# A change to a kernel

A Trainium2 kernel in raw Bass. Each change is traced through the code before it is run; then its result is given, and at the end why.

## The inputs

From the reference program:

~~~python
kernel_name = 'mk_gnn_resnorm_d2_gnn_r16_06e600'
~~~

The reference program's inputs, by name, type and shape:

~~~text
x: float32 [3125, 128]
src: int32 [100000]
dst: int32 [100000]
L0_gnn_W_self1: float32 [128, 128]
L0_gnn_W_neigh1: float32 [128, 128]
L0_gnn_b1: float32 [128]
L0_gnn_W_self2: float32 [128, 128]
L0_gnn_W_neigh2: float32 [128, 128]
L0_gnn_b2: float32 [128]
L1_gnn_W_pre0: float32 [256, 128]
L1_gnn_b_pre0: float32 [128]
L1_gnn_W_post0: float32 [1664, 128]
L1_gnn_b_post0: float32 [128]
L1_gnn_W_lin0: float32 [128, 128]
L1_gnn_b_lin0: float32 [128]
L1_gnn_ln_w0: float32 [128]
L1_gnn_ln_b0: float32 [128]
L1_gnn_W_pre1: float32 [256, 128]
L1_gnn_b_pre1: float32 [128]
L1_gnn_W_post1: float32 [1664, 128]
L1_gnn_b_post1: float32 [128]
L1_gnn_W_lin1: float32 [128, 128]
L1_gnn_b_lin1: float32 [128]
L1_gnn_ln_w1: float32 [128]
L1_gnn_ln_b1: float32 [128]
~~~

## The kernel

This version passes the check below. Parts that the changes do not touch are left out, as marked.

~~~python
import concourse.bass as bass
from concourse import mybir
from contextlib import ExitStack
import itertools
F32 = mybir.dt.float32
I32 = mybir.dt.int32
BF16 = mybir.dt.bfloat16
F16 = mybir.dt.float16
ALU = mybir.AluOpType
ACT = mybir.ActivationFunctionType
AX = mybir.AxisListType
P = 128
F = 128
N = 3125
E = 100000
NB = 125
NT = N // NB
WIN = 7
STEPS = 784
# ... lines 20 to 25 left out
NG = 5
GT = NT // NG
BATCHES = [range(0, 18), range(18, NT)]
BIG = 3.0e38
# ... lines 30 to 37 left out
WT = 2
CODES = NT * SLICE
# ... lines 40 to 69 left out
RING = 3
# ... lines 71 to 77 left out
FIRST_USE, LAST_USE = {}, {}
# ... lines 79 to 81 left out
        LAST_USE[part_of(_s, _a)] = _s
# ... lines 83 to 126 left out
TURNED_IN = [[] for _ in range(NSLOT)]
for _k in range(NBATCH):
    TURNED_IN[max(ROW_SLOT[_k * BATCH] - 1, 0)].append(_k)
# ... lines 130 to 135 stand in the diff
ITEM_BASE = {d: 1 + NG * sum(ITEMS[c] for c in DENSE[:i]) for i, d in enumerate(DENSE)}
EVAC = {"sage0": 1, "sage1": 1, "pre0": 0, "pre1": 0}
EVAC_BASE = {d: 1 + NG * sum(EVAC[c] for c in DENSE[:i]) for i, d in enumerate(DENSE)}
# ... lines 139 to 142 left out
W_SAGE, W_PRE, W_LIN, W_POST = [0, 2], [4, 6], [8, 9], [10, 10]
W_X = 23
NW = 26
V_B, V_BPRE, V_BPOST, V_BLIN, V_LNW, V_LNB = [0, 1], [2, 7], [3, 8], [4, 9], [5, 10], [6, 11]
# ... lines 147 to 150 left out
def gnn_kernel(nc, x, src, dst, w_self1, w_neigh1, b1, w_self2, w_neigh2, b2,
# ... lines 152 to 154 left out
    with ctx:
        def sb(name, shape, dt=F32):
            return ctx.enter_context(nc.sbuf_tensor(name, shape, dt))
        def sem(name):
            return ctx.enter_context(nc.semaphore(name))
# ... lines 160 to 171 left out
        spill = nc.dram_tensor("spill", [P, NT * 2 * F], F32).ap()
        X = sb("X", [P, NT, F])
# ... lines 174 to 180 stand in the diff
        EXT = big[:, 0:NT * 2 * F].rearrange("p (a f) -> p a f", f=2 * F)
        A = sb("A", [P, 2, NT, P], BF16)
        S = sb("S", [P, RING * 4 * PART * P], BF16)
        pick = S[:].rearrange("p (r b a d) -> p r b a d", r=RING, b=4, a=PART)
# ... lines 185 to 187 left out
        rowsf = scanned[:]
        rows = rowsf[:, 0:2 * WIN * F].rearrange("p (w s f) -> p w s f", w=2, s=WIN)
        histf = rowsf[:, 2 * WIN * F:2 * WIN * 3 * F]
# ... lines 191 to 205 left out
        weights = sb("weights", [P, NW, F])
        vectors = sb("vectors", [P, NV, F])
        ident = sb("ident", [P, P])
# ... lines 209 to 212 left out
        lanem = sb("lanem", [P, P])
# ... lines 214 to 217 left out
        tiny = sb("tiny", [P, 48])
        slices = sb("slices", [P, 4 * COLS])
        stats = sb("stats", [P, 2, GT, 2])
        icol = sb("icol", [P, 5, NT], I32)
        fixI = sb("fixI", [P, 2], I32)
# ... lines 223 to 232 stand in the diff
        hot_s = histf[:, 0:PT * P].bitcast(BF16).rearrange("p (h c t) -> p h c t", h=2, t=PT)
        o = PT * P
        plain_s = histf[:, o:o + PT * P].bitcast(BF16).rearrange("p (h c t) -> p h c t", h=2, t=PT)
        o += PT * P
        hot_c = histf[:, o:o + PT * CODES].bitcast(BF16).rearrange("p (h t c) -> p h t c", h=2, c=CODES)
# ... lines 238 to 248 left out
        slice_base = rowsf[:, o:o + NT * PER_BLOCK]
        o += NT * PER_BLOCK
        iota_s = rowsf[:, o:o + P * PT // 2].bitcast(F16).rearrange("p (c t) -> p c t", t=PT)
        o += P * PT // 2
        upper = rowsf[:, o:o + P]
# ... lines 254 to 260 stand in the diff
        ints1 = hf.bitcast(I32)[:, WIDE + 8:2 * WIDE + 8]
        kposI = hf.bitcast(I32)[:, 2 * WIDE + 8:2 * WIDE + STEPS + 8]
# ... lines 263 to 310 left out
        (NODE, CNT, CHUNK, LE, LT, HAS, DEGC, RDEG, LOGD, AMP, ATT, M0, M1, M2, LOG1, RSTD) = \
# ... lines 312 to 315 left out
        run_count, carried, lane_whole = (tiny[:, i:i + 1] for i in (42, 43, 44))
# ... lines 317 to 319 left out
        at = [cf[:, i * STEPS:(i + 1) * STEPS] for i in range(4)] + \
            [yf[:, i * STEPS:(i + 1) * STEPS] for i in range(4)] + \
            [stdf[:, i * STEPS:(i + 1) * STEPS] for i in range(4)]
# ... lines 323 to 330 stand in the diff
        turn = ps[:, 5:7]
        turnf = turn.rearrange("p a b -> p (a b)")
        turn_u = ps[:, 7]
# ... lines 334 to 339 stand in the diff
        dst_in = sem("dst_in")
# ... lines 341 to 345 left out
        dve_chain = sem("dve_chain")
        small_mm = sem("small_mm")
        pe_go = sem("pe_go")
# ... lines 349 to 372 left out
        a_in = [sem("a_in0"), sem("a_in1")]
        parts_ready = sem("parts_ready")
        squares_ready = sem("squares_ready")
        first_casts = sem("first_casts")
        summed = sem("summed")
        sums_out = sem("sums_out")
        rest_consts = sem("rest_consts")
# ... lines 380 to 412 left out
                    self.staged = sem(name + "staged")
# ... lines 414 to 435 left out
        dense_in = sem("dense_in")
# ... lines 437 to 448 left out
        x1_ready = sem("x1_ready")
        h_ready = sem("h_ready")
        rows_ready = sem("rows_ready")
        turned = sem("turned")
        copied = sem("copied")
        product = sem("product")
        evac = sem("evac")
# ... lines 456 to 459 left out
        def flagged(eng):
            eng.wait_ge(flag_ready, 1)
            return eng.value_load(flagI[0:1, 0:1], min_val=0, max_val=1)
# ... lines 463 to 467 left out
        block = ctx.enter_context(nc.Block())
        @block.sync
        def _(sp):
# ... lines 471 to 511 left out
            def store_history(r):
                z = general
                sp.wait_ge(z.start, r + 1)
                with sp.Fori(0, NIT) as it:
                    for w in range(2):
                        sp.wait_ge(z.scan_ops, it * (4 * WIN) + (SCAN0 + 2 * WIN * (2 * NIT * r + w + 1)))
                        sp.dma_start(hist_general[:, bass.ds((it * 2 + w) * (WIN * 2 * F), WIN * 2 * F)],
                                     histf[:, w * WIN * 2 * F:(w + 1) * WIN * 2 * F]).then_inc(z.stored[w], 16)
            def load_part(l, n):
                g, q = n // NPART, n % NPART
                r = (l * NPARTS + n) % RING
                if l * NPARTS + n >= RING:
                    free = l * NSLOT + LAST_USE[n - RING] if n >= RING else \
                        (l - 1) * NSLOT + LAST_USE[NPARTS + n - RING]
                    sp.wait_ge(lifted, free + 1)
                blocks = GROUPS[g]
                sp.dma_start(pick[:, r, 0:len(blocks)].rearrange("p b a d -> p b (a d)"),
                             picks_v[:, blocks[0]:blocks[-1] + 1, q * PART * P:(q + 1) * PART * P])\
                    .then_inc(pick_in[r], 16)
# ... lines 531 to 537 stand in the diff
                    for i in SCANNED[s]:
                        if i % BATCH < BATCH - 1:
# ... lines 540 to 546 left out
            def general_sums(g):
                with sp.If(flagged(sp)):
                    if g < 2:
                        sp.wait_ge(table_ready, g + 1)
                        sp.dma_start(by_block(tables[0]), (X, H)[g][:]).then_inc(table_in, 16)
                    else:
                        sp.wait_ge(reload_ask, g - 1)
                        sp.dma_start(idx, saved_idx).then_inc(reloaded, 16)
                        sp.dma_start(neg, saved_neg).then_inc(reloaded, 16)
                        store_history(EXTREME_RUN[g - 2])
                        sp.wait_ge(spill_ready, g - 1)
                        sp.dma_start(spill, EXT.rearrange("p a f -> p (a f)")).then_inc(spilled, 16)
                    store_history(SUM_RUN[g])
                    if g > 1:
# ... lines 561 to 566 stand in the diff
            sp.dma_start(rest_lists[0:P * LIST].rearrange("(p k) a -> p (k a)", p=P), r_bits[:, 0:LIST])\
# ... lines 568 to 574 stand in the diff
                    fill(l)
                    at = W_POST[1]
                    sp.dma_start(weights[:, at, :], w_post1[0:F, :]).then_inc(post1_in, 16)
                    for j in range(3):
                        sp.dma_start(weights[:, at + 1 + j:at + 11 + j:3, :],
                                     w_post1[(1 + 4 * j) * F:(5 + 4 * j) * F, :]
                                     .rearrange("(a p) f -> p a f", p=P)).then_inc(post1_in, 16)
# ... lines 582 to 587 stand in the diff
                                 Y[:, g * GT:(g + 1) * GT]).then_inc(table_done, 16)
                if l == 1:
                    sp.wait_ge(xh_ready, 1)
                    sp.dma_start(x_plus_h, X[:].rearrange("p a f -> p (a f)")).then_inc(xh_out, 16)
# ... lines 592 to 595 left out
            sp.dma_start(H[:].rearrange("p a f -> p (a f)"), x_plus_h).then_inc(xh_in, 16)
            for g in range(NG):
                sp.wait_ge(out_ready, g + 1)
                sp.dma_start(out[g * GT * NB:(g + 1) * GT * NB, :].rearrange("(b p) f -> p b f", p=NB),
                             Y[0:NB, g * GT:(g + 1) * GT, :]).then_inc(out_stored, 16)
            sp.wait_ge(out_stored, 16 * NG)
        @block.scalar
        def _(act):
# ... lines 604 to 615 left out
            at = W_POST[0]
# ... lines 617 to 654 left out
            def take_sums(k, b, bank, width):
                act.wait_ge(summed, b + (NT * k + 3))
                if width == F:
                    nc.scalar.activation(msf[:, bass.ds(b * F, F)], acc[:, bank, 0:F], ACT.Copy,
                                         scale=RDEG[:, bass.ds(b, 1)]).then_inc(sums_out, 1)
                else:
                    nc.scalar.copy(msf[:, bass.ds(b * F, F)], acc[:, bank, 0:F])
                    nc.scalar.copy(msf[:, bass.ds(b * F + NT * F, F)], acc[:, bank, F:2 * F])\
                        .then_inc(sums_out, 1)
            def finish_part(b, slot, q):
# ... lines 665 to 668 left out
                nc.scalar.activation(piece, piece, ACT.Abs, bias=half_down, scale=1.0).then_inc(counts_made, 1)
# ... lines 670 to 676 left out
            def make_block(b, slot, first=False):
                act.wait_ge(summed, b + 1)
                act.wait_ge(a_stored[slot], (b - slot) * 16 + 16)
                for j in range(PIECES):
                    act.wait_ge(tallied, b * PIECES + (j + 3))
                    nc.scalar.activation(A[:, slot, :, j * STEP * SLICE:(j + 1) * STEP * SLICE],
                                         acc[:, (slot + j) % 2, 0:STEP * CODES].rearrange("p (d a) -> p a d", a=NT),
                                         ACT.Abs, bias=half_up, scale=1.0).then_inc(counted, 1)
                    if not first:
                        for q in FINISH_AT.get(j, ()):
                            finish_part(b - 1, 1 - slot, q)
                if not first:
                    take_sums(0, b - 1, 2 + 1 - slot, F)
# ... lines 690 to 707 stand in the diff
            def lhs_copies(d, g):
                n = ITEMS[d]
                for q in range(n):
                    act.wait_ge(turned, g * n + (ITEM_BASE[d] + q))
                    act.wait_ge(product, g * n + (ITEM_BASE[d] + max(q - 1, 0)))
                    nc.scalar.copy(lhs[:, q % 2, :], turnf[:, 0:GT * P]).then_inc(copied, 1)
# ... lines 714 to 724 stand in the diff
                    act.wait_ge(rows_ready, NG * l + g + 1)
                    nc.scalar.copy(XS[0:NB, at, 0, 0:F], Y[0:NB, at])
                    nc.scalar.activation(STD[:, at], Y[:, at], ACT.Square).then_inc(first_casts, 1)
                    act.wait_ge(first_casts, 2 * (NG * l + g) + 1)
                    nc.scalar.copy(XS[0:NB, at, 0, F:2 * F], STD[0:NB, at]).then_inc(first_casts, 1)
            def squares_of(z, g, r):
                with act.Fori(0, NIT) as it:
                    for w in range(2):
                        act.wait_ge(z.landed[w], it * (16 * WIN) + 16 * WIN * (NIT * r + 1))
                        act.wait_ge(z.scan_ops, it * (4 * WIN) + (SCAN0 + 2 * WIN * (2 * NIT * r + w - 1)))
# ... lines 735 to 757 left out
            def general_sums(g):
                with act.If(flagged(act)):
                    squares_of(general, g, SUM_RUN[g])
                    if g > 1:
                        act.wait_ge(general.sums_in, g - 1)
                        if g == 2:
                            act.sem_inc(general.part_copied, 1)
                        with act.Fori(0, NT) as b:
                            operands_of(general, g - 2, b)
                            deviation_of(general, g - 2, b)
                            turned_of(general, g - 2, b)
# ... lines 769 to 774 left out
            def main_scan(l):
# ... lines 776 to 780 left out
                for s in range(NSLOT):
                    for batch in TURNED_IN[s]:
                        negate(l, batch)
                    if 0 < s <= len(FOLDS):
                        at = W_POST[l] + 4 * (s - 1)
# ... lines 786 to 805 left out
            def post(l):
                for g in range(NG):
                    root(first_root(l, g))
                    act.wait_ge(scales_ready, NG * l + g + 1)
                    for t in range(GT):
                        y = tile(Y[:], g * GT + t)
                        nc.scalar.activation(y, y, ACT.Identity, bias=shifts[:, t:t + 1],
                                             scale=scales[:, t:t + 1]).then_inc(normed, 1)
# ... lines 814 to 825 left out
            take_sums(0, NT - 1, 2, F)
            for w in range(2):
                act.wait_ge(a_stored[w], 16 * (1 + 2 * ((NT + 1 - w) // 2)))
# ... lines 829 to 843 stand in the diff
                post(l)
        @block.gpsimd
        def _(pool):
            nc.gpsimd.memset(ident[:], 0.0).then_inc(pool_chain, 1)
# ... lines 848 to 851 left out
            nc.gpsimd.iota(sliceI, pattern=[[P, COLS]], base=0, channel_multiplier=1).then_inc(consts, 1)
            nc.gpsimd.iota(nodeI, pattern=[[NB, NT]], base=0, channel_multiplier=1).then_inc(consts, 1)
            nc.gpsimd.iota(kposI, pattern=[[1, STEPS]], base=0, channel_multiplier=0).then_inc(consts, 1)
            nc.gpsimd.iota(jcodeI, pattern=[[1, CODES]], base=0, channel_multiplier=0).then_inc(consts, 1)
# ... lines 856 to 859 left out
            nc.gpsimd.affine_select(out=ident[:], in_=ident[:], compare_op=ALU.not_equal, fill=1.0,
                                    base=0, pattern=[[-1, P]], channel_multiplier=1).then_inc(consts, 1)
            nc.gpsimd.affine_select(out=shift, in_=shift, compare_op=ALU.not_equal, fill=1.0,
                                    base=1, pattern=[[-1, P]], channel_multiplier=1).then_inc(consts, 1)
            nc.gpsimd.affine_select(out=wrap, in_=wrap, compare_op=ALU.not_equal, fill=1.0,
                                    base=-(NB - 1), pattern=[[P, P]], channel_multiplier=1)\
                .then_inc(consts, 1)
            nc.gpsimd.affine_select(out=limit[:], in_=limit[:], compare_op=ALU.not_equal, fill=200.0,
                                    base=-NB, pattern=[[0, 1]], channel_multiplier=1).then_inc(pool_chain, 1)
            pool.wait_ge(pool_chain, 5)
            nc.gpsimd.affine_select(out=limit[:], in_=limit[:], compare_op=ALU.not_equal, fill=200.0,
                                    base=-NB - 1, pattern=[[0, 1]], channel_multiplier=1).then_inc(consts, 1)
# ... lines 872 to 895 left out
            nc.gpsimd.affine_select(out=upper, in_=upper, compare_op=ALU.is_ge, fill=0.0,
                                    base=0, pattern=[[1, P]], channel_multiplier=-1).then_inc(upper_made, 1)
# ... lines 898 to 945 left out
            def general_sums(g):
                with pool.If(flagged(pool)):
                    if g < 2:
                        pool.wait_ge(table_in, 16 * (g + 1))
                    else:
# ... lines 951 to 956 stand in the diff
            nc.gpsimd.memset(r_wrap, 0.0).then_inc(pool_chain, 1)
            pool.wait_ge(pool_chain, 7)
            nc.gpsimd.affine_select(out=r_shift, in_=r_shift, compare_op=ALU.not_equal, fill=1.0,
                                    base=1, pattern=[[-1, P]], channel_multiplier=1).then_inc(rest_consts, 1)
            nc.gpsimd.affine_select(out=r_wrap, in_=r_wrap, compare_op=ALU.not_equal, fill=1.0,
                                    base=-(NB - 1), pattern=[[P, P]], channel_multiplier=1)\
                .then_inc(rest_consts, 1)
            pool.wait_ge(rest_out, 16)
            for b in range(NT):
                nc.gpsimd.indirect_dma_start(
                    out=restI[:, b:b + 1], out_offset=None, in_=rest_rows,
                    in_offset=bass.IndirectOffsetOnAxis(ap=lastI[:, b:b + 1], axis=0)).then_inc(rest_in, 16)
            pool.wait_ge(lists_out, 32)
            for i in range(3):
# ... lines 971 to 977 stand in the diff
                general_sums(2 + l)
        @block.tensor
        def _(pe):
            pe.sem_inc(product, 1)
            pe.sem_inc(tallied, 2)
            pe.sem_inc(summed, 2)
            pe.sem_inc(ext_product, PRE)
            pe.wait_ge(consts, 10)
            pe.wait_ge(pe_go, 1)
            nc.tensor.matmul(acc[:, 0, 0:NS], ones[0:1, :], sampF, start=True, stop=True).then_inc(small_mm, 1)
            def add_block(k, b, bank, slot, width, a0, a1):
                if a0 == 0:
                    pe.wait_ge(sums_out, b + (NT * k + 1))
                for a in range(a0, a1):
                    for c in range(3):
                        m = nc.tensor.matmul(acc[:, bank, 0:width], A[0:NB, slot, a, :], XS[0:NB, a, c, 0:width],
                                             start=a == 0 and c == 0, stop=a == NT - 1 and c == 2)
                if a1 == NT:
                    m.then_inc(summed, 1)
# ... lines 997 to 1006 left out
            def make_block(b, slot, first=False):
                for j in range(PIECES):
# ... lines 1009 to 1011 left out
                    for t in range(PT):
                        at = t // WT * CODES
# ... lines 1014 to 1024 left out
            pe.wait_ge(pe_go, 2)
            nc.tensor.matmul(turn_u[:, 0:NT], shift, LE, start=True, stop=False)
            nc.tensor.matmul(turn_u[:, 1:NT], wrap, LE[:, 0:NT - 1], start=False, stop=True)\
                .then_inc(small_mm, 1)
            pe.wait_ge(pe_go, 3)
            nc.tensor.matmul(turn_u[:, 0:1], ones[0:NB], tiny[0:NB, 0:1], start=True, stop=True)
            nc.tensor.matmul(turn_u[:, 1:2], ones[:], tiny[:, 1:2], start=True, stop=True)
            nc.tensor.matmul(turn_u[:, 2:3], ones[:], run_count, start=True, stop=True)\
                .then_inc(small_mm, 1)
            pe.wait_ge(parts_ready, 1)
# ... lines 1035 to 1038 left out
            add_block(0, NT - 1, 2, 0, F, 0, NT)
            pe.wait_ge(pe_go, 4)
            nc.tensor.matmul(acc[:, 3, 0:P], tiny[:, 4:5].to_broadcast([P, P]), ident[:],
                             start=True, stop=True)
            pe.wait_ge(upper_made, 2)
# ... lines 1044 to 1058 stand in the diff
                for h in range(2):
                    t = nc.tensor.transpose(turn[:, h, 0:P], tail[:, h * F:(h + 1) * F], ident[:])
# ... lines 1061 to 1115 left out
            def main_scan(l):
# ... lines 1117 to 1123 left out
                def piece(b, a):
                    if b == 0 and a % GT == 0:
                        pe.wait_ge(squares_ready, NG * l + a // GT + 1)
                    if a == 0:
                        pe.wait_ge(a_in[b % 2], 16 * (b // 2 + 1 + (k - 1) * ((NT + 1 - b % 2) // 2)))
                    add_block(k, b, b % 2, b % 2, 2 * F, a, a + 1)
                def fold_blocks(i):
                    at = W_POST[l] + 4 * i
                    return [weights[:, at + q, :] if at + q < W_POST[l] + 13 else vectors[:, V_BPOST[l], :]
                            for q in range(FOLDS[i])]
                def fold(s):
                    n = len(FOLDS) * l
                    if s == FOLD_SLOT + 1:
                        pe.wait_ge(pe_go, 6 + l)
                        nc.tensor.matmul(acc[:, 3, 0:3 * F], operandsT[:, 2], three(W_X), start=True, stop=True)\
                            .then_inc(fold_product, 1)
                    if 0 < s <= len(FOLDS):
                        pe.wait_ge(fold_copied, n + s)
                        if s > 1:
                            pe.wait_ge(folded, n + s - 1)
                        for q in range(FOLDS[s - 1]):
                            m = nc.tensor.matmul(acc[:, 3, q * F:(q + 1) * F], operandsT[:, q],
# ... lines 1146 to 1191 left out
            def general_sums(g):
                with pe.If(flagged(pe)):
                    if g > 1:
                        carries(general, EXTREME_RUN[g - 2], SCAN0 + 4 * WIN * NIT * (EXTREME_RUN[g - 2] + 1))
                    carries(general, SUM_RUN[g], SCAN0 + 4 * WIN * NIT * (SUM_RUN[g] + 1))
                    if g == 2:
                        pe.sem_inc(general.part_turned, 1)
                        pe.sem_inc(general.part_product, 1)
                    if g > 1:
                        with pe.Fori(0, NT) as b:
                            turn_operands(general, g - 2, b)
                            use_all_operands(g - 2, b)
            def dense_pre(l, d, source, gate):
                def turn_group(g):
                    pe.wait_ge(copied, ITEM_BASE[d] + g)
                    pe.wait_ge(gate, g + 1)
                    for t in range(GT):
                        m = nc.tensor.transpose(pre_turn[:, t * P:(t + 1) * P],
                                                source[:, (g * GT + t) * F:(g * GT + t + 1) * F], ident[:])
                    m.then_inc(turned, 1)
                pe.wait_ge(evac, EVAC_BASE[d])
                if l == 1:
                    pe.wait_ge(scales_ready, NG)
                turn_group(0)
                for g in range(NG):
                    if g + 1 < NG:
                        turn_group(g + 1)
                    pe.wait_ge(copied, ITEM_BASE[d] + g + 1)
                    if g > 1:
                        pe.wait_ge(rows_ready, NG * l + g - 1)
                    for t in range(GT):
# ... lines 1223 to 1237 stand in the diff
                        m.then_inc(turned, 1)
                        pe.wait_ge(copied, g * n + (ITEM_BASE[d] + q + 1))
                        if q == 0:
                            pe.wait_ge(evac, g * EVAC[d] + EVAC_BASE[d])
                        c0, c1, first, final = at[q]
                        for t in range(GT):
                            m = nc.tensor.matmul(acc[:, t, c0:c1], lhs[:, q % 2, t * P:(t + 1) * P],
# ... lines 1245 to 1266 stand in the diff
                general_sums(2 + l)
                post(l)
        @block.vector
        def _(dve):
            v = nc.vector
            chain = [0]
            link_sem = [dve_chain]
            general_links = [0]
            def link(ins):
                chain[0] += 1
                ins.then_inc(link_sem[0], 1)
                dve.wait_ge(link_sem[0], chain[0])
            def over_f(t):
                return t.unsqueeze(2).to_broadcast([P, NT, F])
            def over_n(i, n=NT):
                return vectors[:, i, :].unsqueeze(1).to_broadcast([P, n, F])
# ... lines 1283 to 1542 left out
            def tiles(t, g):
                return t.rearrange("p a f -> p (a f)")[:, bass.ds(g * (GT * F), GT * F)]\
                    .rearrange("p (a f) -> p a f", f=F)
# ... lines 1546 to 1629 left out
            def general_sums(g):
# ... lines 1631 to 1633 left out
                with dve.If(flagged(dve)):
# ... lines 1635 to 1654 left out
                    dve.wait_ge(general.ext_in[0], 16 * NT * (SUM_RUN[g] + 1))
                    link(v.tensor_copy(MEAN, EXT[:, :, 0:F]))
# ... lines 1657 to 1662 stand in the diff
                        if g == 2:
                            dve.sem_inc(general.partial, 1)
                        dve.sem_inc(general.sums_in, 1)
                        with dve.Fori(0, NT) as b:
# ... lines 1667 to 1671 left out
            def evacuate(d, step):
                n, m = ITEMS[d], EVAC[d]
                if d == "sage0":
                    dve.sem_inc(dense_in, 1)
                for g in range(NG):
# ... lines 1677 to 1683 stand in the diff
                link(v.tensor_scalar(r_open, neg, -1.0, None, ALU.is_lt))
                link(v.tensor_copy(r_rest, later))
                link(v.tensor_tensor_scan(r_place, ones[:, 0:1].to_broadcast([P, STEPS]), r_rest, 0.0,
# ... lines 1687 to 1696 left out
                own_end, lane_at, passed, end0, end1, end2, base = (tiny[:, i:i + 1] for i in range(8, 15))
# ... lines 1698 to 1721 left out
                for i in range(10):
# ... lines 1723 to 1725 left out
                    link(v.copy_predicated(other[:, 0:STEPS - by], r_bits[:, by:STEPS], now[:, by:STEPS]))
# ... lines 1727 to 1732 stand in the diff
                left = base
                for block, end in zip(drawn[1:], (end1, end2)):
                    link(v.tensor_tensor(left, end, lane_at, ALU.subtract))
# ... lines 1736 to 1754 left out
                link(v.tensor_scalar(kfirst, kfirst, lane_at, -1.0, ALU.add, ALU.add))
                link(v.tensor_copy(fixI[:, 1:2], kfirst))
                dve.wait_ge(rest_in, 16 * NT)
# ... lines 1758 to 1766 stand in the diff
                link(v.tensor_scalar(restI, CNT, float(ZERO_ROW), None, ALU.add))
            def moments_of_group(mark, need):
                for t in range(GT):
                    mark(v.bn_stats(bn[:, GT + t, :], staged[:, 1, t, :]))
                need()
                for t in range(GT):
                    mark(v.bn_aggr(stats[:, 1, t, :], bn[:, GT + t, :]))
            def mark(ins):
                chain[0] += 1
                ins.then_inc(dve_chain, 1)
                return chain[0]
            def need(k=None):
                dve.wait_ge(dve_chain, chain[0] if k is None else k)
# ... lines 1780 to 1793 left out
            def hidden(g):
                h = tiles(H[:], g)
                link(v.tensor_tensor(h, acc[:, :, 0:F], over_n(V_B[0], GT), ALU.add))
                dve.sem_inc(evac, 1)
# ... lines 1798 to 1826 stand in the diff
                cols = len(GROUPS[g]) * NB
                bank = SELECT_BANKS[n % 2]
                dve.wait_ge(selected, n + 1)
                if i == 0:
                    v.tensor_copy(top[:, :, 0:cols], ps[:, bank:bank + 2, 0:cols]).then_inc(topped, 1)
# ... lines 1832 to 1917 left out
            def post(l):
# ... lines 1919 to 1978 left out
                def result(g0, asked, mark, need):
                    normalise(tiles(Y[:], g0), 1, asked, mark, need)
                    dve.sem_inc(out_ready, 1)
# ... lines 1982 to 2003 left out
                if l == 1:
                    result(NG - 1, second_root(NG - 1), mark, need)
            dve.sem_inc(main.partial, 1)
            for l, inp in ((0, X), (1, H)):
                d = f"pre{l}"
# ... lines 2009 to 2015 stand in the diff
                split_rows(l, 1)
                main_scan(l)
                general_sums(2 + l)
# ... lines 2019 to 2025 left out
def kernel(**inputs):
# ... lines 2027 to 2031 left out
    for name in _INS:
        a = np.ascontiguousarray(inputs[name])
        arrays[f"in_{name}"] = a
        args.append(nc.dram_tensor(f"in_{name}", a.shape, mybir.dt.from_np(a.dtype), kind="ExternalInput").ap())
# ... lines 2036 to 2038 left out
~~~

## The check

Each version is built for the chip and then run in the instruction-level simulator with its race detector on. The run must end, and the outputs must be finite and agree with the reference within bounds. A version can fail by a data race, a semaphore race, a deadlock, NaN or inf, wrong values, a read of memory that it has not written, or a refusal by the build. The simulator fills memory that was never written with NaN and refuses most reads of bytes that still belong to an earlier tile. The race detector takes semaphore waits and drains, with what follows from them, as order. Queue order serves between TensorE's matmuls and transposes, except in the row-tile case below; on another engine it does not order a compute instruction's write after an earlier compute instruction's read, whatever the distance. It also counts as data races, when nothing orders them, two engines on one PSUM bank and 32-partition quadrant, reads included; two matmuls from different row tiles of one tiling mode into one bank and quadrant; and two Pool instructions in which different Q7 cores both read or both write the same 16 partitions, the cores being counted from each operand's start partition. A wait on an engine's compute instruction covers its earlier compute instructions. Most reads of SBUF or PSUM bytes last written under another tensor's name are refused, padding included.

## Change 1, to the kernel above

~~~diff
--- before.py
+++ after.py
@@ -130,6 +130,22 @@
     assert _k < LANES_RING or ROW_SLOT[(_k - LANES_RING + 1) * BATCH] <= max(ROW_SLOT[_k * BATCH] - 1, 0)
 def ring_uses(r, n):
     return (n - r + LANES_RING - 1) // LANES_RING
+H_TURN = {3: 0, 9: 1, 12: 2, 18: 3, 22: 4}
+MEAN_TURN = {5: 0, 10: 1, 15: 2, 20: 3, NT - 1: 4}
+MEAN_USE = {6: 0, 11: 1, 16: 2, 21: 3, NT - 1: 4}
+X1_TURN = {16: 0, 17: 1, 19: 2, 23: 3, NT - 1: 4}
+X1_USE = {17: 0, 18: 1, 20: 2, NT - 2: 3, NT - 1: 4}
+ROOT_AT = {10: 0, 12: 1, 17: 2, 22: 3, NT - 1: 4}
+REST_AT = 15
+assert all(b > g * GT + GT - 1 or g == NG - 1 for b, g in MEAN_TURN.items())
+def turns_behind(b):
+    return [(kind, at[b]) for kind, at in (("h", H_TURN), ("mean", MEAN_TURN), ("x1", X1_TURN)) if b in at]
+def uses_behind(b):
+    return [(kind, at[b]) for kind, at in (("mean", MEAN_USE), ("x1", X1_USE)) if b in at]
+TURN_NO = {u: n for n, u in enumerate(itertools.chain.from_iterable(turns_behind(b) for b in range(NT)))}
+USES = list(itertools.chain.from_iterable(uses_behind(b) for b in range(NT)))
+USED = {u: sum(2 if kind == "mean" else 1 for kind, _ in USES[:n + 1]) for n, u in enumerate(USES)}
+assert len(TURN_NO) == 3 * NG and len(USES) == 2 * NG
 SUM, EXTREME = 0, 1
 DENSE = ["sage0", "sage1", "pre0", "pre1"]
 ITEMS = {"sage0": 2, "sage1": 2, "pre0": 1, "pre1": 1}
@@ -174,7 +190,8 @@
         H = sb("H", [P, NT, F])
         C = sb("C", [P, NT, F])
         Y = sb("Y", [P, NT, F])
-        MS = sb("MS", [P, 2, NT, F])
+        sums_t = sb("sums_t", [P, (2 * NT + 1) * F])
+        MS = sums_t[:, 0:2 * NT * F].rearrange("p (m a f) -> p m a f", m=2, f=F)
         MEAN, STD = MS[:, 0], MS[:, 1]
         big = sb("big", [P, NT * 3 * F])
         XS = big[:].bitcast(BF16).rearrange("p (a c f) -> p a c f", c=3, f=2 * F)
@@ -223,10 +240,11 @@
         flagI = sb("flagI", [1, 1], I32)
         lhs = rowsf[:, 0:2 * GT * P].rearrange("p (a b) -> p a b", a=2)
         lhs_ext = rowsf[:, 0:3 * 2 * P].rearrange("p (a b) -> p a b", a=3)
-        staged = rowsf[:, 9 * P:9 * P + 2 * GT * F].rearrange("p (s t f) -> p s t f", s=2, f=F)
-        o = 9 * P + 2 * GT * F
+        o = 2 * GT * P
+        staged = rowsf[:, o:o + 2 * GT * F].rearrange("p (s t f) -> p s t f", s=2, f=F)
+        o += 2 * GT * F
         bn = rowsf[:, o:o + 2 * GT * 6].rearrange("p (t c) -> p t c", c=6)
-        squares = MS[:].rearrange("p m a f -> p (m a f)")[:, 0:2 * WIN * F]\
+        squares = sums_t[:, 0:2 * WIN * F]\
             .rearrange("p (w s f) -> p w s f", w=2, s=WIN)
         keep = A[:].rearrange("p s a d -> p (s a d)").bitcast(F32)[:, 0:STEPS]
         PT = STEP * WT
@@ -254,7 +272,7 @@
         o += P
         assert o <= 2 * WIN * F
         hf, cf, yf = (t[:].rearrange("p a b -> p (a b)") for t in (H, C, Y))
-        msf = MS[:].rearrange("p m a f -> p (m a f)")
+        msf = sums_t[:, 0:2 * NT * F]
         stdf = STD.rearrange("p a f -> p (a f)")
         WIDE = HALO + STEPS
         dstI = hf.bitcast(I32)[:, 0:WIDE + 1]
@@ -323,8 +341,9 @@
         (r_k, r_open, r_rest, r_place, r_count, r_head, r_load) = at[0:7]
         r_kI, r_int0, r_int1, r_bits, r_mask = (t.bitcast(I32) for t in at[7:12])
         drawn = [t.bitcast(I32)[:, 0:LANE] for t in (r_load, r_open, r_head)]
-        r_shift = histf[:, 0:P]
-        r_wrap = histf[:, P:2 * P]
+        r_shift = rowsf[:, 2 * WIN * 2 * F:2 * WIN * 2 * F + P]
+        r_wrap = rowsf[:, 2 * WIN * 2 * F + P:2 * WIN * 2 * F + 2 * P]
+        assert 4 * GT * P + 2 * GT * 6 <= 2 * WIN * 2 * F
         extreme_low = (H, X)
         ps = ctx.enter_context(nc.psum_tensor("ps", [P, 8, 512], F32))
         acc = ps[:, 0:5]
@@ -334,6 +353,11 @@
         pre_turn = ps[:, 0:2].rearrange("p a b -> p (a b)")
         pre_out = [ps[:, 2 + 3 * i:4 + 3 * i].rearrange("p a (h c) -> p (a h) c", c=F)[:, 0:GT] for i in range(2)]
         x_turned = C
+        h_turned, mean_turned = lhs[:, 0], lhs[:, 1]
+        early_turn = ps[:, 4:6].rearrange("p a b -> p (a b)")
+        early_out = ps[:, 2:4].rearrange("p a (h c) -> p (a h) c", c=F)[:, 0:GT]
+        early_rows = ps[:, 6:8].rearrange("p a (h c) -> p (a h) c", c=F)[:, 0:GT]
+        turn_r = ps[:, 7, 2 * P:4 * P]
         consts = sem("consts")
         pool_chain = sem("pool_chain")
         x_in = sem("x_in")
@@ -531,7 +555,8 @@
             def main_scan(l):
                 loads = {}
                 for n in range(NPARTS):
-                    loads.setdefault(0 if n < RING else LAST_USE[n - RING] + 2, []).append(n)
+                    if n >= RING:
+                        loads.setdefault(LAST_USE[n - RING] + 2, []).append(n)
                 for s in range(NSLOT):
                     for n in loads.get(s, ()):
                         load_part(l, n)
@@ -561,6 +586,7 @@
                         sp.wait_ge(unspill_ready, g - 1)
                         sp.dma_start(EXT.rearrange("p a f -> p (a f)"), spill).then_inc(spilled, 16)
             general_sums(0)
+            general_sums(1)
             sp.wait_ge(rest_ready, 1)
             sp.dma_start(rest_rows.rearrange("(p k) a -> p (k a)", p=P), r_kI).then_inc(rest_out, 16)
             sp.wait_ge(rest_ready, 2)
@@ -568,7 +594,6 @@
                 .then_inc(lists_out, 16)
             sp.dma_start(rest_lists[P * LIST:].rearrange("(p k) a -> p (k a)", p=P), r_bits[:, 0:4])\
                 .then_inc(lists_out, 16)
-            general_sums(1)
             for l in range(2):
                 if l == 1:
                     sp.wait_ge(ext_product, NT + PRE)
@@ -582,6 +607,8 @@
                 else:
                     sp.wait_ge(rows_ready, 1)
                     fill(l)
+                for n in range(RING):
+                    load_part(l, n)
                 for g in range(NG):
                     sp.wait_ge(rows_ready, NG * l + g + 1)
                     sp.dma_start(by_block(tables[1 + l])[:, g * GT:(g + 1) * GT],
@@ -690,18 +717,6 @@
             def load_block(b, slot):
                 act.dma_start(A[:, slot].rearrange("p a d -> p (a d)"),
                               counts_v[:, bass.ds(b, 1), :].rearrange("p b q -> p (b q)")).then_inc(a_in[slot], 16)
-            def sums(k, width):
-                act.wait_ge(parts_ready, k + 1)
-                load_block(0, 0)
-                load_block(1, 1)
-                with act.Fori(0, NT // 2 - 1) as i:
-                    for s in range(2):
-                        take_sums(k, i * 2 + s, s, width)
-                        load_block(i * 2 + (s + 2), s)
-                take_sums(k, NT - 3, 0, width)
-                load_block(NT - 1, 0)
-                take_sums(k, NT - 2, 1, width)
-                take_sums(k, NT - 1, 0, width)
             def root(group):
                 act.wait_ge(root_ask, group + 1)
                 nc.scalar.activation(M2[:, 0:GT], M1[:, 0:GT], ACT.Sqrt).then_inc(root_did, 1)
@@ -714,11 +729,41 @@
             def dense(d):
                 with act.Fori(0, NG) as g:
                     lhs_copies(d, g)
+            def copy_x_turned(g, source):
+                nc.scalar.copy(x_turned[:, g * GT:(g + 1) * GT].rearrange("p a f -> p (a f)"),
+                               source[:, 0:GT * P]).then_inc(copied, 1)
             def dense_pre(d):
                 for g in range(NG):
                     act.wait_ge(turned, ITEM_BASE[d] + g)
-                    nc.scalar.copy(x_turned[:, g * GT:(g + 1) * GT].rearrange("p a f -> p (a f)"),
-                                   pre_turn[:, 0:GT * P]).then_inc(copied, 1)
+                    copy_x_turned(g, pre_turn)
+            def copy_turned(kind, g):
+                base = ITEM_BASE["sage1"]
+                act.wait_ge(turned, base + TURN_NO[kind, g])
+                if kind == "x1":
+                    copy_x_turned(g, early_turn)
+                else:
+                    if g > 0:
+                        act.wait_ge(product, base + USED["mean", g - 1])
+                    nc.scalar.copy(h_turned if kind == "h" else mean_turned, early_turn[:, 0:GT * P])\
+                        .then_inc(copied, 1)
+            def second_sums():
+                act.wait_ge(parts_ready, 2)
+                general_means = flagged(act)
+                load_block(0, 0)
+                load_block(1, 1)
+                for b in range(NT):
+                    act.wait_ge(summed, b + (NT + 3))
+                    at = general_means * ((2 * NT - b) * F) + b * F
+                    nc.scalar.activation(sums_t[:, bass.ds(at, F)], acc[:, b % 2, 0:F], ACT.Copy,
+                                         scale=RDEG[:, b:b + 1]).then_inc(sums_out, 1)
+                    if b + 2 < NT:
+                        load_block(b + 2, b % 2)
+                    for kind, g in turns_behind(b):
+                        if kind == "x1" and b in ROOT_AT and b == NT - 1:
+                            root(ROOT_AT[b])
+                        copy_turned(kind, g)
+                    if b in ROOT_AT and b < NT - 1:
+                        root(ROOT_AT[b])
             def cast_rows(l):
                 for g in range(NG):
                     at = slice(g * GT, (g + 1) * GT)
@@ -829,15 +874,11 @@
             act.sem_inc(main.part_copied, 1)
             general_sums(0)
             dense("sage0")
-            sums(1, F)
             general_sums(1)
-            lhs_copies("sage1", 0)
-            with act.Fori(1, NG) as g:
-                lhs_copies("sage1", g)
-                root(g - 1)
-            root(NG - 1)
+            second_sums()
             for l in range(2):
-                dense_pre(f"pre{l}")
+                if l == 1:
+                    dense_pre("pre1")
                 cast_rows(l)
                 main_scan(l)
                 general_sums(2 + l)
@@ -951,6 +992,7 @@
                         gather_all(EXTREME_RUN[g - 2], tables[g - 1])
                     gather_all(SUM_RUN[g], tables[max(g - 1, 0)])
             general_sums(0)
+            general_sums(1)
             pool.wait_ge(found, 5)
             nc.gpsimd.iota(r_kI, pattern=[[1, STEPS]], base=0, channel_multiplier=0).then_inc(rest_consts, 1)
             nc.gpsimd.memset(r_shift, 0.0).then_inc(pool_chain, 1)
@@ -971,7 +1013,6 @@
                 nc.gpsimd.indirect_dma_start(
                     out=drawn[i], out_offset=None, in_=rest_lists,
                     in_offset=bass.IndirectOffsetOnAxis(ap=laneI[:, i:i + 1], axis=0)).then_inc(lanes_in, 16)
-            general_sums(1)
             for l in range(2):
                 pool.wait_ge(table_done, 16 * NG * (1 + l))
                 gather_rest(l)
@@ -1044,15 +1085,6 @@
             nc.tensor.matmul(acc[:, 3, P:2 * P], run_count.to_broadcast([P, P]), upper,
                              start=True, stop=True).then_inc(small_mm, 1)
             pe.wait_ge(weights_in, 16 * 24)
-            def sums(k, width):
-                pe.wait_ge(parts_ready, k + 1)
-                def block(b, s):
-                    pe.wait_ge(a_in[s], (b - s) * 8 + 16 * (1 + (k - 1) * ((NT + 1 - s) // 2)))
-                    add_block(k, b, s, s, width, 0, NT)
-                with pe.Fori(0, NT // 2) as i:
-                    block(i * 2, 0)
-                    block(i * 2 + 1, 1)
-                block(NT - 1, 0)
             def carries(z, g, scanned_all):
                 pe.wait_ge(z.scan_ops, scanned_all)
                 tail = lanes[:, ((g + 1) * NBATCH - 1) % LANES_RING, BATCH - 1] if z is main else hist[:, 1, WIN - 1]
@@ -1223,15 +1255,12 @@
                         m = nc.tensor.matmul(pre_out[g % 2][:, t, :], x_turned[:, g * GT + t, :],
                                              weights[:, W_PRE[l] + 1, :], start=True, stop=True)
                     m.then_inc(product, 1)
-            def dense(k, d, sources, rhs, at, gate=None):
+            def dense(k, d, sources, rhs, at):
                 n = ITEMS[d]
-                if gate is None:
-                    pe.wait_ge(dense_in, k + 1)
+                pe.wait_ge(dense_in, k + 1)
                 for g in range(NG):
                     for q in range(n):
                         pe.wait_ge(copied, g * n + (ITEM_BASE[d] + q))
-                        if gate is not None:
-                            pe.wait_ge(gate, g + 1)
                         for t in range(GT):
                             m = nc.tensor.transpose(turnf[:, t * P:(t + 1) * P],
                                                     sources[q][:, (g * GT + t) * F:(g * GT + t + 1) * F], ident[:])
@@ -1245,22 +1274,65 @@
                                                  weights[:, rhs[q]:rhs[q] + (c1 - c0) // F, :]
                                                  .rearrange("p a f -> p (a f)"), start=first, stop=final)
                         m.then_inc(product, 1)
+            def turn_early(kind, g):
+                base = ITEM_BASE["sage1"]
+                if kind == "mean":
+                    pe.wait_ge(sums_out, NT + 2 + (g + 1) * GT)
+                if kind == "x1":
+                    pe.wait_ge(x1_ready, g + 1)
+                source = {"h": H, "mean": MEAN, "x1": X}[kind]
+                pe.wait_ge(copied, base + TURN_NO[kind, g])
+                for t in range(GT):
+                    m = nc.tensor.transpose(early_turn[:, t * P:(t + 1) * P], source[:, g * GT + t, :], ident[:])
+                m.then_inc(turned, 1)
+            def use_early(kind, g):
+                base = ITEM_BASE["sage1"]
+                pe.wait_ge(copied, base + TURN_NO[kind, g] + 1)
+                if kind == "mean":
+                    pe.wait_ge(copied, base + TURN_NO["h", g] + 1)
+                    pe.wait_ge(evac, EVAC_BASE["sage1"] + g)
+                    for t in range(GT):
+                        nc.tensor.matmul(early_out[:, t, :], h_turned[:, t * P:(t + 1) * P],
+                                         weights[:, W_SAGE[1], :], start=True, stop=False)
+                        m = nc.tensor.matmul(early_out[:, t, :], mean_turned[:, t * P:(t + 1) * P],
+                                             weights[:, W_SAGE[1] + 1, :], start=False, stop=True)
+                    m.then_inc(product, 2)
+                else:
+                    if g > 0:
+                        pe.wait_ge(rows_ready, g)
+                    for t in range(GT):
+                        m = nc.tensor.matmul(early_rows[:, t, :], x_turned[:, g * GT + t, :],
+                                             weights[:, W_PRE[0] + 1, :], start=True, stop=True)
+                    m.then_inc(product, 1)
+            def count_rest():
+                pe.wait_ge(rest_consts, 3)
+                pe.wait_ge(pe_go, 5)
+                nc.tensor.matmul(turn_r[:, 0:NT], r_shift, M2, start=True, stop=False)
+                nc.tensor.matmul(turn_r[:, 1:NT], r_wrap, M2[:, 0:NT - 1], start=False, stop=True)
+                nc.tensor.matmul(turn_r[:, P:2 * P], lane_whole.to_broadcast([P, P]), ident[:],
+                                 start=True, stop=True).then_inc(small_mm, 1)
+            def second_sums():
+                pe.wait_ge(parts_ready, 2)
+                for b in range(NT):
+                    pe.wait_ge(a_in[b % 2], 16 * (b // 2 + 1))
+                    add_block(1, b, b % 2, b % 2, F, 0, NT)
+                    if b == REST_AT:
+                        count_rest()
+                    turns, uses = turns_behind(b), uses_behind(b)
+                    while turns or uses:
+                        if uses and uses[0] not in turns:
+                            use_early(*uses.pop(0))
+                        else:
+                            turn_early(*turns.pop(0))
             flat = lambda t: t.rearrange("p a f -> p (a f)")
             general_sums(0)
             dense(0, "sage0", [flat(X[:]), flat(MEAN)], [W_SAGE[0], W_SAGE[0] + 1],
                   [(0, F, True, False), (0, F, False, True)])
-            sums(1, F)
-            pe.wait_ge(rest_consts, 3)
-            pe.wait_ge(pe_go, 5)
-            nc.tensor.matmul(turn_u[:, 0:NT], r_shift, M2, start=True, stop=False)
-            nc.tensor.matmul(turn_u[:, 1:NT], r_wrap, M2[:, 0:NT - 1], start=False, stop=True)
-            nc.tensor.matmul(turn_u[:, P:2 * P], lane_whole.to_broadcast([P, P]), ident[:], start=True, stop=True)\
-                .then_inc(small_mm, 1)
             general_sums(1)
-            dense(1, "sage1", [flat(H[:]), flat(MEAN)], [W_SAGE[1], W_SAGE[1] + 1],
-                  [(0, F, True, False), (0, F, False, True)])
-            for l, inp in ((0, X), (1, H)):
-                dense_pre(l, f"pre{l}", flat(inp[:]), (x1_ready, h_ready)[l])
+            second_sums()
+            for l in range(2):
+                if l == 1:
+                    dense_pre(l, "pre1", flat(H[:]), h_ready)
                 main_scan(l)
                 pe.wait_ge(lowered, NSLOT * (l + 1))
                 carries(main, l, REST * (l + 1))
@@ -1657,6 +1729,8 @@
                     link(v.tensor_copy(STD, EXT[:, :, F:2 * F]))
                     if g < 2:
                         link(v.tensor_tensor(MEAN, MEAN, over_f(RDEG), ALU.mult))
+                    if g == 1:
+                        link(v.memset(big[:], 0.0))
                     if g > 1:
                         dve.sem_inc(unspill_ready, 1)
                         dve.wait_ge(spilled, 16 * (2 * (g - 2) + 2))
@@ -1677,7 +1751,7 @@
                     dve.wait_ge(product, g * n + (ITEM_BASE[d] + n))
                     step(g)
                 dve.wait_ge(evac, EVAC_BASE[d] + NG * m)
-            def draw_rest():
+            def list_rest():
                 dve.sem_inc(found, 1)
                 dve.wait_ge(rest_consts, 1)
                 link(v.tensor_copy(r_k, r_kI))
@@ -1727,6 +1801,9 @@
                     now, other = other, now
                 link(v.tensor_scalar(r_bits[:, 0:LIST], now[:, 0:LIST], 8191, None, ALU.bitwise_and))
                 dve.sem_inc(rest_ready, 1)
+            def draw_rest():
+                lane_at, passed, end0, end1, end2, base = (tiny[:, i:i + 1] for i in range(9, 15))
+                own_end = tiny[:, 8:9]
                 dve.wait_ge(lists_out, 32)
                 dve.wait_ge(lanes_in, 16 * 3)
                 j, late = r_k[:, 0:LANE], r_mask[:, 0:LANE]
@@ -1758,9 +1835,9 @@
                 link(v.tensor_scalar(M2, restI, P * REST - 1.0, 1.0, ALU.min, ALU.add))
                 dve.sem_inc(pe_go, 1)
                 dve.wait_ge(small_mm, 5)
-                link(v.tensor_scalar(lanem[:], turn_u[:, P:2 * P], BIG, -BIG, ALU.mult, ALU.add))
+                link(v.tensor_scalar(lanem[:], turn_r[:, P:2 * P], BIG, -BIG, ALU.mult, ALU.add))
                 link(v.tensor_scalar(CNT, LT, 0.5, None, ALU.is_gt))
-                link(v.tensor_tensor(CNT, CNT, turn_u[:, 0:NT], ALU.mult))
+                link(v.tensor_tensor(CNT, CNT, turn_r[:, 0:NT], ALU.mult))
                 link(v.tensor_tensor(CNT, CNT, M2, ALU.not_equal))
                 link(v.scalar_tensor_tensor(CNT, M2, -1.0 - NEUTRAL_ROW, CNT, ALU.add, ALU.mult))
                 link(v.scalar_tensor_tensor(CNT, CNT, float(NEUTRAL_ROW - ZERO_ROW), HAS, ALU.add, ALU.mult))
@@ -1798,29 +1875,39 @@
                 link(v.tensor_scalar(h, h, 0.0, None, ALU.max))
                 take_apart(h, tiles(Y[:], g), g, 0)
             evacuate("sage0", hidden)
+            general_sums(1)
             dve.sem_inc(parts_ready, 1)
-            draw_rest()
-            dve.wait_ge(sums_out, 2 * NT + 2)
-            general_sums(1)
-            def result(g, mark, need, first=False):
-                dve.wait_ge(product, g * ITEMS["sage1"] + (ITEM_BASE["sage1"] + ITEMS["sage1"]))
-                y = tiles(Y[:], g)
-                mark(v.tensor_tensor(y, acc[:, :, 0:F], over_n(V_B[1], GT), ALU.add))
+            def result(g):
+                dve.wait_ge(product, ITEM_BASE["sage1"] + USED["mean", g])
+                mark(v.tensor_tensor(staged[:, 0], early_out, over_n(V_B[1], GT), ALU.add))
                 need()
                 dve.sem_inc(evac, 1)
-                if not first:
-                    scaled(g - 1, mark, need)
-                mark(v.tensor_tensor(staged[:, 1], y, tiles(X[:], g), ALU.add))
+                mark(v.tensor_tensor(staged[:, 1], staged[:, 0], tiles(X[:], g), ALU.add))
                 need()
                 moments_of_group(mark, need)
                 ask_root(1, mark, need)
-            def scaled(g, mark, need):
+            def scaled(g):
                 normalise(tiles(X[:], g), 1, g, mark, need)
                 dve.sem_inc(x1_ready, 1)
-            dve.sem_inc(dense_in, 1)
-            for g in range(NG):
-                result(g, mark, need, first=g == 0)
-            scaled(NG - 1, mark, need)
+            def early_split(g):
+                dve.wait_ge(product, ITEM_BASE["sage1"] + USED["x1", g])
+                v.tensor_tensor(tiles(Y[:], g), early_rows, over_n(V_BPRE[0], GT), ALU.add).then_inc(rows_ready, 1)
+            list_rest()
+            for g in range(2):
+                result(g)
+                scaled(g)
+            draw_rest()
+            result(2)
+            early_split(0)
+            scaled(2)
+            early_split(1)
+            early_split(2)
+            result(3)
+            scaled(3)
+            early_split(3)
+            result(4)
+            scaled(4)
+            early_split(4)
             def take_top(l, s):
                 n = l * NSLOT + s
                 g, i = slot_group(s), s % PAIRS
@@ -2009,7 +2096,8 @@
                 def split(g):
                     v.tensor_tensor(tiles(Y[:], g), pre_out[g % 2], over_n(V_BPRE[l], GT), ALU.add)\
                         .then_inc(rows_ready, 1)
-                evacuate(d, split)
+                if l == 1:
+                    evacuate(d, split)
                 dve.wait_ge(rows_ready, NG * (l + 1))
                 open_scan(main, looped=False, before=lanes[:, (l * NBATCH - 1) % LANES_RING, BATCH - 1])
                 split_rows(l, 0)
~~~

### Trace

1. Hunks in order.
- Schedule tables: H_TURN, MEAN_TURN, MEAN_USE, X1_TURN, X1_USE, ROOT_AT, REST_AT = 15, TURN_NO, USED.
- `sums_t` replaces MS with one extra F-wide column block; `staged` and `bn` move in `rowsf`; `squares` and `msf` are re-viewed.
- `r_shift` and `r_wrap` move to `rowsf` column 3584 and up.
- New PSUM views: `early_turn` banks 4-5, `early_out` banks 2-3, `early_rows` banks 6-7, `turn_r` bank 7 columns 256-511.
- SP: `general_sums(1)` moves earlier; the first RING part loads move after `fill`.
- ACT: `sums` and the sage1/pre0 copies become `second_sums`; `copied`, `sums_out`, `root` are used.
- Pool: `general_sums(1)` moves earlier.
- PE: `sums`, dense sage1 and pre0 become `second_sums` with `turn_early`, `use_early`, `count_rest`; `turned`, `product`, `small_mm` are used.
- DVE: `big` is cleared in the general path; `draw_rest` is split into `list_rest` and `draw_rest`; `result`, `scaled` and `early_split` interleave; `evacuate` runs for l = 1 only.

2. `rowsf` layout. With GT = 5, `lhs` takes 2*5*128 = 1280 columns, `staged` 1280 more, `bn` 60, ending at 2620. `r_shift` starts at 2*7*2*128 = 3584. They are disjoint, as the new assert states. The whole size of `scanned` is left out.

3. The spare row of `sums_t`. `at = general_means * ((2 * NT - b) * F) + b * F` gives b*F when the flag is 0 and 50*F when it is 1. The tensor has 51*F columns, so b = 24 and the spare row are both inside.

4. Is the single `early_turn` buffer overwritten before its copy? `pe.wait_ge(copied, base + TURN_NO[kind, g])` waits for every earlier early copy. At b = 24 the loop turns mean 4, uses mean 4, turns x1 4, uses x1 4; ACT copies in the same order. That closes the buffer.

5. Can `mean_turned` or `h_turned` be overwritten under matmuls? ACT waits `product >= base + USED["mean", g - 1]` before either copy. Group 1's h copy at b = 9 follows the use at b = 6. Closed.

6. Is `early_out` reread in time? The matmuls of mean g wait `evac >= EVAC_BASE["sage1"] + g`, which is 6 + g; `result(g - 1)` increments after reading `early_out`. Closed.

7. Mean readiness: `sums_out >= NT + 2 + (g + 1) * GT`. The add_block wait of `b + NT*k + 1` fits two initial credits, so 27 + 5(g + 1) means that group's five sums are done. Group 0 is turned at b = 5, group 4 at b = 24. Closed.

8. Deadlock around `count_rest`? PE at b = 15 waits for pe_go 5. DVE reaches that through result(0), scaled(0), result(1), scaled(1). These need uses at b = 6 and 11 and roots at ACT b = 10 and 12, all before b = 15. Then result(2) needs the use at b = 16, and scaled(2) the root at b = 17; x1 use 1 at b = 18 needs early_split(0), which follows result(2). Scaled(2) precedes the turn at b = 19. Scaled(3) follows the root at b = 22 and precedes the turn at b = 23. No cycle appears.

9. Does x1's copy overwrite `C` while `draw_rest` still reads `r_k`, a slice of `cf`? The turn of x1 0 comes at b = 16, after PE's wait on pe_go 5. The printed uses of `r_k` in `draw_rest` come before that increment; the later printed lines use `lanem`, CNT, LT, M2, HAS and `restI`. Closed for the printed lines.

10. What does bank 7 hold at b = 15 to 17? `turn_r = ps[:, 7, 2 * P:4 * P]` is bank 7. `early_rows` takes five 128-column tiles from banks 6-7, four to a bank, so tile t = 4 is bank 7, columns 0-127. The columns are disjoint but the bank is shared, over all 128 partitions. The Trainium skill's PSUM page says that two engines on one bank and quadrant collide even at different addresses, a read included.

11. DVE reads `turn_r` twice, in `v.tensor_scalar(lanem[:], turn_r[:, P:2 * P], ...)` and `v.tensor_tensor(CNT, CNT, turn_r[:, 0:NT], ...)`, after `dve.wait_ge(small_mm, 5)`. PE gives that increment at the end of `count_rest`, at b = 15. Which later PE wait depends on those reads before PE writes bank 7 again?

12. PE from there on:
- b = 15: turn mean 2, gated by `sums_out` and `copied`.
- b = 16: add_block 16; use mean 2 needs `evac >= 8`, met by result(0) and result(1), both before `draw_rest`; turn x1 0 needs `x1_ready >= 1`, from scaled(0), also before `draw_rest`.
- b = 17: add_block 17 needs `sums_out`, an ACT sum. `uses[0]` is ("x1", 0) and turns holds only ("x1", 1), so use x1 0 runs first.

Use x1 0 waits only on `copied`; with g = 0 the line `if g > 0: pe.wait_ge(rows_ready, g)` is skipped. Its t = 4 matmul writes bank 7.

13. Could ACT carry the order? The copy of x1 0 is at ACT b = 16 and waits only for `turned`. The last root before it is root(1) at b = 12, asked for by result(1), before `draw_rest`. Root(2), the first one after `draw_rest`, comes at b = 17 after ACT's copy there, and PE's use x1 0 does not wait for it. The `a_in` loads are issued by ACT with no DVE wait. So no chain runs from the `turn_r` reads to the bank 7 write.

14. For later groups, `rows_ready >= 1` at b = 18 follows early_split(0), after `draw_rest`; only group 0 is exposed. The replaced code read `turn_u` while dense sage1 used other banks.

15. Weighing: buffers, counts and progress hold in the printed lines. The one open pair is DVE's reads of `turn_r` in bank 7 against PE's first `early_rows` matmul into bank 7. Nothing orders them on any schedule. The forecast is a PSUM bank race near the end of the second summation.

Verdict before the run: it fails with a data race (chance of passing: 8 in 100).

### Result

The version failed with a data race.

~~~text
PsumBankConflict: PSUM bank conflict (core 0): PE WRITE(ps) and the earlier DVE READ(ps) both use PSUM bank 7, partitions 0-31, and nothing orders them: the earlier instruction is DVE instruction #892 and engine PE is only synchronized with DVE instructions through #889.
Prior Instruction I-18588 : DVE TensorTensor wait:S[dve_chain]>=341 out=[dt.float32@small_set+25:[[400, 128], [1, 25]]] in=[dt.float32@small_set+25:[[400, 128], [1, 25]], dt.float32@ps_set+3840:[[4096, 128], [1, 25]]] op=AluOpType.mult  update:S[dve_chain]++1
Current Instruction I-8930 :  PE Matmult out=[dt.float32@ps_set+3584:[[4096, 128], [1, 128]]] in=[dt.float32@weights_set+640:[[3328, 128], [1, 128]], dt.float32@C_set+512:[[3200, 128], [1, 128]]] start_tensor_calc=True stop_tensor_calc=True tile_size=(128, 128) tile_position=(0, 0)  update:S[product]++1
~~~

## Trying a fix

Steps 11 to 13 found it: DVE #892 is the `turn_r[:, 0:NT]` multiply, and the PE write at 3584 is the t = 4 tile of x1 0, while PE knows DVE only through #889. The `g == 0` use needs a wait that follows `draw_rest`; `evac` from `result(2)` supplies it.

~~~diff
--- before.py
+++ after.py
@@ -1301,4 +1301,6 @@
                     if g > 0:
                         pe.wait_ge(rows_ready, g)
+                    else:
+                        pe.wait_ge(evac, EVAC_BASE["sage1"] + 3)
                     for t in range(GT):
                         m = nc.tensor.matmul(early_rows[:, t, :], x_turned[:, g * GT + t, :],
~~~

The count is 6 + 3 = 9, reached only in `result(2)`, after both linked reads of `turn_r`. That increment needs the use of mean 2 at b = 16, which PE issues before x1 0 at b = 17, and it precedes `ask_root`, so no cycle forms. Later groups already wait on `rows_ready`. The remaining risk is a second fault in the left-out PSUM use of `main_scan` or in the general path. Chance of passing: 84 in 100.

The patched version passed the check.

The run confirms the forecast: with `evac` at 9 the check passes, though the patched version was not run on a chip. The patch cures the fault with a real order. It asks slightly more than the reads need: x1 0 also waits for the rest of `draw_rest` and the first add of `result(2)`, an overlap given up. An increment right after the second `turn_r` read, with its own wait, would be tighter.

## Why change 1 failed

The Trainium skill's PSUM page gives the rule: two engines may not be in one bank and 32-partition quadrant at once, even at disjoint columns. On a chip an overlap raises `PSUM_COLLISION` and mostly gives the reader wrong data. Before the change, `draw_rest()` ended before the second `dve.sem_inc(dense_in, 1)`, and dense sage1 waited for that, so the `turn_u` reads were over.

The trace in hindsight. The trace's forecast was right, by the true cause. Steps 10 to 13 decided it.

Step 15 is false in "near the end of the second summation": the write follows add_block 17 of blocks 0 to 24, with seven still to come. Step 14's last sentence is false as to time: the `turn_u` reads were over before dense sage1 started; that it used other banks is true.

The first result shows that the run got as far as this write. The pass of the patched version, which keeps the layouts and schedules, then bears out the progress argument of step 8 for the inputs of the check. Step 9 rests on left-out lines of `draw_rest`, as it marked, and step 2 leaves the size of `scanned` open; the pass showed no fault in either.

To carry over. When a new schedule lets two engines use one PSUM bank and 32-partition quadrant, find the wait that orders each pair of accesses, even at disjoint columns. Check the first group separately: the wait that orders the later groups may be skipped for g = 0.
